# A change to a kernel

A Trainium2 kernel in raw Bass. Each change is traced through the code before it is run; then its result is given, and at the end why.

## The inputs

From the reference program:

~~~python
kernel_name = 'mk_hybrid_d1_jaxref_r8_b95f43'
~~~

The reference program's inputs, by name, type and shape:

~~~text
L0_attn_a_x: float32 [16, 256, 128]
L0_attn_a_Wq: float32 [128, 128]
L0_attn_a_Wk: float32 [128, 128]
L0_attn_a_Wv: float32 [128, 128]
L0_attn_a_Wbeta: float32 [64, 128]
L0_attn_a_bbeta: float32 [64]
L0_attn_a_Wmix: float32 [64, 128]
L0_attn_a_bmix: float32 [64]
L0_attn_a_Wout: float32 [128, 128]
L0_attn_a_bout: float32 [128]
L0_attn_a_ln_g: float32 [128]
L0_attn_a_ln_b: float32 [128]
L0_attn_b_Wq: float32 [128, 128]
L0_attn_b_bq: float32 [128]
L0_attn_b_Wk: float32 [128, 8]
L0_attn_b_bk: float32 [8]
L0_attn_b_Wv: float32 [128, 8]
L0_attn_b_bv: float32 [8]
L0_attn_b_Wo: float32 [128, 128]
L0_attn_b_bo: float32 [128]
L0_ffn_Wg: float32 [8, 128, 512]
L0_ffn_Wu: float32 [8, 128, 512]
L0_ffn_Wd: float32 [8, 512, 128]
~~~

## The kernel

This version passes the check below. Parts that the changes do not touch are left out, as marked.

~~~python
from collections import namedtuple
from contextlib import ExitStack
import numpy as np
import concourse.bass as bass
from concourse import mybir
F32 = mybir.dt.float32
F32R = mybir.dt.float32r
BF16 = mybir.dt.bfloat16
ALU = mybir.AluOpType
ACT = mybir.ActivationFunctionType
AX = mybir.AxisListType
P = 128
NSEQ, SEQ, C = 16, 256, 128
TOK = 512
SUB = TOK // P
NT = NSEQ * SEQ // TOK
SPT = TOK // SEQ
HA, DA, MA = 32, 4, 2
HB, DB = 16, 8
NE, FFN = 8, 512
FC = FFN // P
# ... lines 22 to 24 left out
NG, NJ = 4, 4
# ... lines 26 to 29 left out
HFRING = 3
WRING = 3
def constants():
# ... lines 33 to 56 left out
    for j in range(NJ):
        hi = np.zeros((P, P), np.float32)
        lo = np.zeros((P, P), np.float32)
        for g in range(NG):
            for x in range(DB):
                src = (NJ * g + j) * DB + x
# ... lines 63 to 86 left out
UNIT = NE * FC
TANH = (NT - 1) * UNIT
# ... lines 89 to 92 left out
LAG = 3
# ... lines 94 to 99 left out
BQK_TILE = 4
BQK_SLOT = a_slot(BQK_TILE) + 2
G_FIRST = a_slot(0) - 15
G_LAST = ffn_slot(2 * NT - 1) + UNIT + LAG + 2
# ... lines 104 to 128 stand in the diff
    if key[0] == "back":
        return back_cell(key[1])[2]
# ... lines 131 to 143 stand in the diff
        for name, (r, point, _) in A_CELL.items():
            put(a_slot(t) + r, point, ("a", t, name))
        for name, (r, point, _) in B_CELL.items():
            put(b_slot(t) + r, point, ("b", t, name))
# ... lines 148 to 161 left out
def after(eng, sem, n):
    if n > 0:
        eng.wait_ge(sem, n)
def program(nc, a_x, a_Wq, a_Wk, a_Wv, a_Wbeta, a_bbeta, a_Wmix, a_bmix, a_Wout, a_bout, a_ln_g, a_ln_b,
            b_Wq, b_bq, b_Wk, b_bk, b_Wv, b_bv, b_Wo, b_bo, f_Wg, f_Wu, f_Wd, consts, out):
    ctx = ExitStack()
    with ctx:
        def sb(name, shape, dt=F32):
            return ctx.enter_context(nc.sbuf_tensor(name, shape, dt))
        def sem(name):
            return ctx.enter_context(nc.semaphore(name))
        def sems(prefix, names):
            return namedtuple(prefix, names)(*[sem(f"{prefix}_{n}") for n in names.split()])
        def spread(ap, n):
# ... lines 176 to 191 stand in the diff
            at, w = CPOS[name]
            return CST[:, at:at + w]
        ident = cst("ident")
# ... lines 195 to 206 left out
        MASKB = sb("MASKB", [P, 3, P], BF16)
# ... lines 208 to 220 left out
        W = sb("W", [P, WRING, 2, 3, FFN], F32R)
        XTH = sb("XTH", [P, 2, TOK], F32R)
        XTL = sb("XTL", [P, 2, TOK], F32R)
        SG = sb("SG", [P, 2, TOK])
        HF = sb("HF", [P, HFRING, TOK])
# ... lines 226 to 231 left out
        at = {"now": arena}
# ... lines 233 to 243 left out
        WRAW = here("WRAW", s_at, 6, P)
        WT = here("WT", s_at + 4 * 768, 6, P)
# ... lines 246 to 279 left out
        KST = take("KST", TOK, dt=F32R)
        Q2 = take("Q2", 2, NJ, SEQ, dt=F32R)
        PT = take("PT", 3 * NG, TOK)
# ... lines 283 to 288 left out
        NM = take("NM", 2, 2, HB)
# ... lines 290 to 293 left out
        pr = sems("prep", "wt wtc la ones wb mask wout ba bmix bqkr bqk zero wh wl wld")
# ... lines 295 to 298 left out
        A = sems("a", "proj roped gated valued u_k u_q ex re phi_k phi_q clip scaled beta scan prod0 prod1 num den dp rc wgt rep "
                      "rs ay y xb z zsum zg zb done")
        B = sems("b", "proj roped u_q u_k hi lo v_ready v_used st_ready st_used kst_ready kst_used row_ready row_used nmh nml "
                      "q2_ready q2_used t_ready t_used pv os turn ro o ot otc out biased done")
        F = sems("f", "gate up sil half mul hh hl hlv down ys back done")
# ... lines 304 to 327 left out
        def b_tiles(g):
            return tiles(g, b_slot, -21, 35)
# ... lines 330 to 343 left out
        def consumed(key):
# ... lines 345 to 351 left out
            if kind == "a":
                if name in PROJ:
                    return proj_read(t, name)
                return {"den": (A.dp, t + 1), "rep0": (A.rs, 2 * t + 1), "rep1": (A.rs, 2 * t + 2),
# ... lines 356 to 358 left out
            if name in ("qst0", "qst1", "qst2", "qst3"):
                return B.st_used, NJ * t + int(name[3]) + 1
            if name == "kst":
                return B.kst_used, t + 1
# ... lines 363 to 370 stand in the diff
                    "ot": lambda: (B.otc, n + 1),
                    "out": lambda: (B.done, n + 1)}[name[0]]()
        def raw_load(sp, x):
# ... lines 374 to 384 left out
        def _(sp):
# ... lines 386 to 388 left out
            sp.dma_start(X[:, 0, :, :], x_tok[:, 0]).then_inc(ld.x0, 16)
# ... lines 390 to 396 left out
            sp.dma_start(X[:, 1, :, :], x_tok[:, 1]).then_inc(ld.x1, 16)
            raw_load(sp, 1)
            for n in range(2, NT):
                sp.dma_start(X[:, n, :, :], x_tok[:, n]).then_inc(ld.x, 16)
# ... lines 401 to 417 left out
            for x in range(NE, 2 * NT * NE):
# ... lines 419 to 424 left out
                if x % NE == 4 and x // NE > NT:
                    t = x // NE - NT - 1
                    sp.wait_ge(F.done, NT + t + 1)
                    sp.dma_start(o_tok[:, t], X[:, t, :, :]).then_inc(stored, 16)
            sp.wait_ge(F.done, 2 * NT)
            sp.dma_start(o_tok[:, NT - 1], X[:, NT - 1, :, :]).then_inc(stored, 16)
            sp.wait_ge(stored, 16 * NT)
        @block.gpsimd
        def _(g):
            def norm_rs(s, t, m):
                g.wait_ge(s.mv, SUB * (m + 1))
                after(g, s.rs, m)
                g.tensor_scalar(t.VE[:, :], t.MV[:, :, 1], LN_EPS, None, ALU.add).then_inc(s.ve, 1)
# ... lines 438 to 441 left out
                g.tensor_tensor(t.NM[:, :], t.MV[:, :, 0], t.RSTD[:, :], ALU.mult).then_inc(s.nm, 1)
# ... lines 443 to 518 left out
            def early(slot):
# ... lines 520 to 526 left out
                half = DB // 2
# ... lines 528 to 530 left out
                if slot == first + 1:
                    g.tensor_copy(hd(1)[:, :, 0:half], wq[:, :, half:DB]).then_inc(pr.wb, 1)
                    g.tensor_copy(hd(1)[:, :, half:DB], wq[:, :, 0:half]).then_inc(pr.wb, 1)
                if slot == first + 2:
                    g.tensor_copy(hd(2), spread(WKB[:, :], HB)).then_inc(pr.wb, 1)
                if slot == first + 3:
                    g.tensor_copy(hd(3)[:, :, 0:half], spread(WKB[:, half:DB], HB)).then_inc(pr.wb, 1)
                    g.tensor_copy(hd(3)[:, :, half:DB], spread(WKB[:, 0:half], HB)).then_inc(pr.wb, 1)
# ... lines 539 to 547 left out
                if slot == first + 6:
                    g.wait_ge(ld.masks, 16)
                    for k in range(2):
                        g.tensor_copy(MASKB[:, k, :], MRAW[:, k, :]).then_inc(pr.mask, 1)
                    g.tensor_copy(MASKB[:, 2, :], ident).then_inc(pr.mask, 1)
# ... lines 553 to 556 left out
                if slot == first + 8:
# ... lines 558 to 560 left out
                    g.tensor_copy(br(1)[:, :, 0:half], bq[:, :, half:DB]).then_inc(pr.bqkr, 1)
                    g.tensor_copy(br(1)[:, :, half:DB], bq[:, :, 0:half]).then_inc(pr.bqkr, 1)
                    g.tensor_copy(br(2), spread(BRAW[:, C:], HB)).then_inc(pr.bqkr, 1)
                    g.tensor_copy(br(3)[:, :, 0:half], spread(BRAW[:, C + half:], HB)).then_inc(pr.bqkr, 1)
                    g.tensor_copy(br(3)[:, :, half:DB], spread(BRAW[:, C:C + half], HB)).then_inc(pr.bqkr, 1)
# ... lines 566 to 584 left out
        def _(act):
            def norm_apply(s, t, m, dst, src):
                act.wait_ge(s.nb, m + 1)
                for k in range(SUB):
                    act.activation(dst[:, k, :], src(k), ACT.Identity, bias=t.NB[:, k:k + 1],
                                   scale=t.RSTD[:, k:k + 1]).then_inc(s.xn, 1)
            def gate_act(n):
# ... lines 592 to 600 stand in the diff
                act.activation(HH[:, n % HRING, :], HF[:, n % HFRING, :], ACT.Copy).then_inc(F.hh, 1)
            def evacuate(s):
                act.wait_ge(F.down, UNIT * (s + 1))
                after(act, F.back, s)
                act.activation(YS[:, :], dbank, ACT.Copy, scale=1.0 if s < NT - 1 else 0.5).then_inc(F.ys, 1)
            def ffn_hi(s, bank):
                act.wait_ge(n_f.tp, s + 1)
                after(act, F.up, UNIT * (s - 1))
                act.activation(XTH[:, s % 2, :], bank, ACT.Copy).then_inc(n_f.hi, 1)
            def in_hi(m, bank):
# ... lines 611 to 616 left out
                act.activation(XH[:, :], bank, ACT.Copy).then_inc(n_in.hi, 1)
            def weights_hi(x):
# ... lines 619 to 622 left out
                act.activation(W[:, x % WRING, 0, :, :], WS[:, x % 2, :, :], ACT.Copy).then_inc(pr.wh, 1)
            def side_a(t, r):
# ... lines 625 to 630 left out
                if r in (-7, -5):
# ... lines 632 to 634 left out
                    act.activation(TB[:, m, :], sbank[bank_of(("a", t, f"b{m}"))], ACT.Tanh, bias=BA[:, 0, m:m + 1],
                                   scale=0.5).then_inc(A.gated, 1)
                if r == -4:
                    act.wait_ge(*proj_done(t, "mx"))
                    after(act, A.wgt, t)
                    act.activation(MIX[:, :], sbank[bank_of(("a", t, "mx"))][:, 0:SEQ], ACT.Tanh, bias=BMIXD[:, 1:2],
                                   scale=0.5).then_inc(A.gated, 1)
                if r == -3:
# ... lines 643 to 646 left out
                    act.activation(EX[:, :, :], U[:, :, :], ACT.Exp).then_inc(A.ex, 1)
# ... lines 648 to 650 left out
                if r in (7, 8):
# ... lines 652 to 654 left out
                    act.activation(RS[:, m, :], sbank[bank_of(("a", t, f"rep{m}"))], ACT.Copy).then_inc(A.rs, 1)
# ... lines 656 to 658 left out
                if r == 30:
                    after(act, n_f.tp, t)
                    norm_apply(n_f, TF, t, XNF, lambda k: X[:, t, k, :])
# ... lines 662 to 673 stand in the diff
                    if t < 2:
                        act.wait_ge(A.zsum, NT - 1 + t)
                    norm_apply(n_in, TIN, NT + t, XN[:, t % 2, :, :], lambda k: X[:, t, k, :])
                if r == -18:
                    in_hi(NT + t, sbank[bank_of(("b", t, "turn"))])
                if r in (-5, -4):
# ... lines 680 to 682 left out
                    act.activation(QKH[:, i, :], QK[:, i, :], ACT.Copy).then_inc(B.hi, 1)
                for j, at in enumerate((-3, -2, -2, -1)):
                    if r == at:
                        act.wait_ge(B.st_ready, NJ * t + j + 1)
                        after(act, B.q2_ready, 4 * t)
# ... lines 688 to 709 stand in the diff
                        act.wait_ge(B.ot, n + 1)
                        after(act, B.out, n)
                        act.activation(OT[:, :], sbank[bank_of(("b", t, ("ot", b)))][:, 0:2 * C], ACT.Copy).then_inc(B.otc, 1)
                if r == 32:
                    after(act, n_f.tp, NT + t)
                    norm_apply(n_f, TF, NT + t, XNF, lambda k: X[:, t, k, :])
                if r == 34:
                    ffn_hi(NT + t, sbank[bank_of(("b", t, "fturn"))])
# ... lines 718 to 724 stand in the diff
            act.wait_ge(pr.bmix, 2)
            for slot in range(G_FIRST, G_LAST + 1):
                for s in range(2 * NT):
                    if slot == ffn_slot(s) + UNIT + LAG:
                        evacuate(s)
# ... lines 730 to 735 stand in the diff
                for t, r in a_tiles(slot):
                    side_a(t, r)
                for t, r in b_tiles(slot):
# ... lines 739 to 743 left out
                if slot == a_slot(NT - 1) + 11:
                    act.wait_ge(pr.zero, 2)
                    act.activation(VF[:, :, DB], ONES[:, 0:SUB], ACT.Copy).then_inc(pr.zero, 1)
                if slot == BQK_SLOT + 1:
                    act.wait_ge(pr.bqk, 1)
                    act.activation(BQK[:, :], abank[:, 0:4], ACT.Copy).then_inc(pr.bqk, 1)
        @block.tensor
        def _(pe):
            SQ, SL, SK, SKL, SKONE, SID = 0, 1, 2 * NJ, 2 * NJ + 1, 2 * NJ + 2, 2 * NJ + 3
            def split_product(dst, wh, wl, xh, xl, start=True, stop=True):
                pe.matmul(dst, wh, xh, start=start, stop=False)
                pe.matmul(dst, wh, xl, start=False, stop=False)
                return pe.matmul(dst, wl, xh, start=False, stop=stop)
            def gate(n):
                s, x, cols = n // UNIT, n // FC, slice(n % FC * P, (n % FC + 1) * P)
                if n % UNIT == 0:
# ... lines 760 to 780 stand in the diff
                low_done(pe, n)
                if n % UNIT == 0:
                    after(pe, F.ys, s)
                w = x % WRING
                split_product(dbank, W[:, w, 0, 2, cols], W[:, w, 1, 2, cols], HH[:, n % HRING, :],
                              HL[:, n % HRING, :], start=(n % UNIT == 0),
                              stop=(n % UNIT == UNIT - 1)).then_inc(F.down, 1)
            def turn(s, m, dst, src):
# ... lines 789 to 797 left out
            def project(t, name, dst):
                pe.wait_ge(n_in.lo, t + 1)
                if name == "mx":
                    for b in range(SPT):
                        cols = slice(b * SEQ, (b + 1) * SEQ)
# ... lines 803 to 817 left out
            def denominators(t, dst):
# ... lines 819 to 825 left out
                x.then_inc(A.den, 1)
# ... lines 827 to 832 left out
            def project_z(t, dst):
                pe.wait_ge(A.y, t + 1)
                for k in range(SUB):
                    cols = slice(k * P, (k + 1) * P)
                    x = pe.matmul(dst[:, cols], Y[:, cols], WOUT[:, :], start=True, stop=True)
                x.then_inc(A.z, 1)
            def a_cell(t, name, dst):
# ... lines 840 to 847 left out
                elif name == "z":
                    project_z(t, dst)
                elif name == "fturn":
                    turn(n_f, t, dst, XNF)
            def rows(t, b, i):
                if (b, i) == (0, 0):
                    pe.wait_ge(B.kst_used, t + 1)
# ... lines 855 to 899 stand in the diff
                for g in range(NG):
                    x = pe.matmul(r3(dst[g * RG:(g + 1) * RG, :], 2)[:, :, P:SEQ], VF[:, 2 * b + 1, :],
                                  r3(PT[:, g, z * SEQ:(z + 1) * SEQ], 2), start=False, stop=True,
                                  skip_group_check=True)
                x.then_inc(B.pv, 1)
            def turn_sums(n, a, dst):
                pe.wait_ge(B.os, 2 * (n + 1))
                for j in range(NJ):
                    at = (j % 2) * SEQ + a * P
                    m = pe.transpose(dst[:, j * P:(j + 1) * P], OS[:, j // 2, at:at + P], ident)
                m.then_inc(B.turn, 1)
            def turn_out(n, dst):
# ... lines 912 to 915 left out
                m.then_inc(B.ot, 1)
# ... lines 917 to 932 left out
            def project_b(t, i, dst):
                pe.wait_ge(n_in.lo, NT + t + 1)
                split_product(dst, WBH[:, i, :], WBL[:, i, :], XH[:, :], XL[:, :]).then_inc(B.proj, 1)
# ... lines 936 to 979 left out
            def side(slot, point):
# ... lines 981 to 983 left out
                for key in CELLS.get((slot, point), []):
# ... lines 985 to 989 left out
                    elif key[0] == "a":
                        a_cell(key[1], key[2], dst)
                    else:
                        b_cell(key[1], key[2], dst)
            pe.wait_ge(ld.tables, 16)
            pe.wait_ge(ld.wa, 96)
            for k in range(6):
                w = P if k in (0, 1, 2, 5) else HA * MA
                src = WRAW[0:w, k, :]
# ... lines 999 to 1005 stand in the diff
            pe.wait_ge(pr.la, 19)
            pe.wait_ge(pr.wout, 2)
            pe.wait_ge(pr.ones, 2)
            pe.wait_ge(pr.ba, 2)
            for slot in range(G_FIRST, G_LAST + 1):
                n = unit_of(slot)
                if n is not None:
# ... lines 1013 to 1021 left out
                if slot == BQK_SLOT:
                    pe.wait_ge(pr.bqkr, 6)
                    pe.wait_ge(A.ay, 2 * BQK_TILE)
                    for k in range(4):
                        m = pe.matmul(abank[:, k:k + 1], BQKR[:, k, :], ONES[0:1, 0:1], start=True, stop=True)
                    m.then_inc(pr.bqk, 1)
                if slot == b_slot(0) - 15:
                    pe.wait_ge(ld.sel, 16)
                    pe.wait_ge(ld.bb, 48)
                    pe.wait_ge(pr.mask, 3 + SUB)
                    pe.wait_ge(pr.wb, 10)
                    pe.wait_ge(pr.zero, 3)
# ... lines 1034 to 1040 stand in the diff
                after(v, s.mv, SUB * m)
                for i in range(SUB):
                    v.bn_stats(t.ST[:, i, :], src(i)).then_inc(s.st, 1)
                v.wait_ge(s.st, SUB * (m + 1))
                after(v, s.nm, m)
                for i in range(SUB):
                    v.bn_aggr(t.MV[:, i, :], t.ST[:, i, :]).then_inc(s.mv, 1)
            def norm_lo(s, m, src, hi, lo):
                v.wait_ge(s.hi, m + 1)
                v.tensor_tensor(lo, src, hi.bitcast(F32), ALU.subtract).then_inc(s.lo, 1)
# ... lines 1051 to 1057 stand in the diff
                v.tensor_tensor(HL[:, n % HRING, :], HF[:, n % HFRING, :], HH[:, n % HRING, :].bitcast(F32),
                                ALU.subtract).then_inc(F.hlv, 1)
            def hidden(n):
                low_done(v, n - HFRING)
                gated = SG[:, n % 2, :]
                if n >= TANH:
                    v.wait_ge(F.half, n - TANH + 1)
# ... lines 1065 to 1071 stand in the diff
                v.tensor_tensor(x, x, by_sub(bank), ALU.add).then_inc(F.done, 1)
            def rope_part(t, k, name, table, dst):
                v.wait_ge(*proj_done(t, name))
                after(v, (A.u_k, A.u_q)[k], t)
                after(v, A.y, t)
                v.tensor_tensor(seqs(dst), seqs(sbank[bank_of(("a", t, name))]), spread(cst(table), SPT),
                                ALU.mult).then_inc(A.roped, 1)
            def phi(t, k):
# ... lines 1080 to 1083 left out
                v.scalar_tensor_tensor(KV[:, 4, :] if k == 0 else PQ[:, :], EX[:, k, :], 1.0, U[:, k, :],
                                       ALU.min, ALU.add).then_inc((A.phi_k, A.phi_q)[k], 1)
            def keyed(t, c):
# ... lines 1087 to 1089 left out
                v.tensor_tensor(KV[:, c, :], KV[:, 4, :], sbank[bank_of(("a", t, f"v{c}"))],
                                ALU.mult).then_inc(A.valued, 1)
            def scan(t, m, c):
# ... lines 1093 to 1096 left out
                v.tensor_tensor_scan(S[:, m, c, :], BETA[:, m, :], KV[:, c, :], 0.0, ALU.mult,
                                     ALU.add).then_inc(A.scan, 1)
            def product(t, c):
                v.wait_ge(A.scan, 10 * t + SCANS.index((0, c)) + 1)
                v.wait_ge(A.phi_q, t + 1)
                v.tensor_tensor(S[:, 0, c, :], S[:, 0, c, :], PQ[:, :], ALU.mult).then_inc(A.prod0, 1)
            def weighted(t, m):
# ... lines 1104 to 1106 left out
                v.tensor_tensor(AY[:, m, :], RS[:, m, :], abank, ALU.mult).then_inc(A.ay, 1)
            def side_a(t, r):
# ... lines 1109 to 1137 left out
                if r == 4:
                    v.wait_ge(A.den, t + 1)
                    v.tensor_scalar(DP[:, :], sbank[bank_of(("a", t, "den"))][:, 0:SEQ], DEN_EPS, None,
                                    ALU.add).then_inc(A.dp, 1)
                    v.wait_ge(A.dp, t + 1)
                    v.reciprocal(RC[:, :], DP[:, :]).then_inc(A.rc, 1)
                if r == 5:
                    v.wait_ge(A.rc, t + 1)
                    v.wait_ge(*proj_read(t, "mx"))
                    after(v, A.rep, 2 * t)
                    v.scalar_tensor_tensor(WGT[:, :], MIX[:, :], 1.0, RC[:, :], ALU.add,
                                           ALU.mult).then_inc(A.wgt, 1)
# ... lines 1150 to 1153 left out
                if r == 21:
# ... lines 1155 to 1157 left out
                    v.tensor_tensor(Z[:, :, :], XN[:, t % 2, :, :], by_sub(sbank[bank_of(("a", t, "z"))]),
                                    ALU.add).then_inc(A.zsum, 1)
                if r == 22:
                    v.wait_ge(A.zsum, t + 1)
                    norm_stats(n_z, TZ, t, lambda i: Z[:, i, :])
                if r == 28:
                    v.wait_ge(A.done, t + 1)
# ... lines 1165 to 1180 stand in the diff
                after(v, B.q2_ready, 2 * (n - 1))
                dst = lambda a, r: NMP[:, b, a, :, :].rearrange("p j (g r) -> p g j r", g=NG)[:, :, :, r]
                src = lambda a: NM[:, b, a, :].rearrange("p (g j) -> p g j", g=NG)
                for a in range(2):
                    v.tensor_copy(dst(a, 3 * DB), src(a)).then_inc(B.nmh, 1)
                v.wait_ge(B.nmh, 2 * (n + 1))
                for a in range(2):
                    v.tensor_tensor(dst(a, 3 * DB + 1), src(a), dst(a, 3 * DB).bitcast(F32),
                                    ALU.subtract).then_inc(B.nml, 1)
            def gather_sums(n, a, bank):
                v.wait_ge(B.turn, 2 * n + a + 1)
# ... lines 1192 to 1197 left out
                v.tensor_tensor(OB[:, a, :, :, :], acc[:, :, :, 0:DB], ro, ALU.mult).then_inc(B.o, 1)
            def residual_b(t, b):
                v.wait_ge(B.out, SPT * t + b + 1)
                v.wait_ge(B.biased, t + 1)
                xs = X[:, t, 2 * b:2 * b + 2, :]
                bank = sbank[bank_of(("b", t, ("out", b)))]
                v.tensor_tensor(xs, xs, bank[:, 0:2 * C].rearrange("p (a c) -> p a c", a=2),
                                ALU.add).then_inc(B.done, 1)
            def rope_b(t, k, name, table, dst, bias):
                v.wait_ge(*bproj_done(t, name))
                after(v, (B.u_q, B.u_k)[k], t)
                v.scalar_tensor_tensor(seqs(dst), seqs(sbank[bank_of(("b", t, name))]), bias, spread(cst(table), SPT),
                                       ALU.add, ALU.mult).then_inc(B.roped, 1)
# ... lines 1211 to 1214 left out
            def copy_v(t):
                src = sbank[bank_of(("b", t, "v"))][:, 0:SUB * DB].rearrange("p (s c) -> p s c", s=SUB)
                v.wait_ge(B.v_ready, t + 1)
                after(v, B.pv, 4 * t)
                v.tensor_tensor(VF[:, :, 0:DB], src, spread(BV[:, :], SUB), ALU.add).then_inc(B.v_used, 1)
            def side_b(t, r):
# ... lines 1221 to 1231 left out
                if r == -6:
                    rope_b(t, 1, "k", "cos_b", B1[:, 1, :], BQK[:, 2:3])
                    rope_b(t, 1, "ks", "sin_b", B2[:, 1, :], BQK[:, 3:4])
                if r == -4:
                    copy_v(t)
                    split_b(t, 0)
                if r == -3:
# ... lines 1239 to 1250 stand in the diff
                    norm_stats(n_f, TF, NT + t, lambda i: X[:, t, i, :])
                if r == 34:
                    norm_lo(n_f, NT + t, sbank[bank_of(("b", t, "fturn"))], XTH[:, t % 2, :], XTL[:, t % 2, :])
# ... lines 1254 to 1256 left out
            v.wait_ge(pr.wtc, 6)
# ... lines 1258 to 1265 left out
            for c in range(DA):
                v.tensor_copy(dh(4 + c), spread(hd(2)[:, c, :], DA)).then_inc(pr.la, 1)
            for m in range(MA):
                hm = WT[:, 3, 0:HA * MA].rearrange("p (h m) -> p m h", m=MA)
                v.tensor_copy(dh(8 + m), spread(hm[:, m, :], DA)).then_inc(pr.la, 1)
# ... lines 1271 to 1279 left out
            v.tensor_scalar(WOUT[:, :], WT[:, 5, :], 0.5, None, ALU.mult).then_inc(pr.wout, 1)
            v.wait_ge(pr.ba, 2)
            v.tensor_tensor(BMIXD[:, 0:1], BA[:, 1, 0:1], BA[:, 1, 1:2], ALU.subtract).then_inc(pr.bmix, 1)
            v.wait_ge(pr.bmix, 1)
            v.tensor_scalar(BMIXD[:, 1:2], BMIXD[:, 0:1], cst("sign"), None, ALU.mult).then_inc(pr.bmix, 1)
# ... lines 1285 to 1302 stand in the diff
                    side_b(t, r)
                for s in range(2 * NT):
                    if slot == ffn_slot(s) + back_cell(s)[0]:
                        residual(s, sbank[bank_of(("back", s))])
# ... lines 1307 to 1340 left out
~~~

## The check

Each version is built for the chip and then run in the instruction-level simulator with its race detector on. The run must end, and the outputs must be finite and agree with the reference within bounds. A version can fail by a data race, a semaphore race, a deadlock, NaN or inf, wrong values, a read of memory that it has not written, or a refusal by the build. The simulator fills memory that was never written with NaN and refuses most reads of bytes that still belong to an earlier tile.

## Change 1, to the kernel above

~~~diff
--- before.py
+++ after.py
@@ -104,25 +104,27 @@
 def unit_of(g):
     s = g // UNIT if g < UNIT * NT else (g - GAP) // UNIT if g >= UNIT * NT + GAP else -1
     return UNIT * s + (g - ffn_slot(s)) if 0 <= s < 2 * NT else None
-A_CELL = {"turn": (-12, 2, 2), "k": (-9, 1, 1), "ks": (-8, 1, 2), "b0": (-8, 2, 3), "q": (-7, 1, 1), "qs": (-6, 1, 2),
-          "b1": (-6, 2, 3), "mx": (-5, 1, 1), "v0": (1, 1, 1), "den": (3, 2, 2), "v1": (4, 1, 1), "v2": (6, 0, 1),
-          "rep0": (6, 1, 2), "rep1": (7, 1, 3), "v3": (8, 1, 1), "z": (20, 2, 3), "fturn": (31, 1, 3)}
+A_CELL = {"turn": (-12, 2, 1), "k": (-9, 1, 0), "ks": (-8, 1, 1), "b0": (-8, 2, 2), "q": (-7, 1, 0), "qs": (-6, 1, 1),
+          "b1": (-6, 2, 2), "mx": (-5, 1, 0), "v0": (1, 1, 0), "den": (3, 2, 1), "v1": (4, 1, 0), "v2": (6, 0, 0),
+          "rep0": (6, 1, 1), "rep1": (7, 1, 2), "v3": (8, 1, 0), "z": (20, 2, 2), "fturn": (31, 1, 2)}
 NUM_POINT = ((13, 1), (17, 1))
-B_CELL = {"turn": (-18, 1, 4), "q": (-8, 1, 1), "qs": (-8, 2, 2), "k": (-7, 1, 3), "ks": (-7, 2, 1), "v": (-5, 1, 3),
-          "qst0": (-3, 1, 1), "qst1": (-3, 2, 2), "qst2": (-2, 1, 3), "qst3": (-2, 2, 1), "kst": (-1, 1, 2),
-          ("stack", 0, 0): (7, 1, 0), ("stack", 0, 1): (7, 2, 1), ("stack", 1, 0): (13, 1, 0),
-          ("stack", 1, 1): (13, 2, 1), ("pv", 0, 0): (16, 1, 4), ("pv", 0, 1): (18, 1, 4), ("sums", 0, 0): (20, 1, 4),
-          ("sums", 0, 1): (21, 1, 4), ("pv", 1, 0): (22, 1, 4), ("pv", 1, 1): (24, 1, 4), ("ot", 0): (25, 1, 0),
-          ("out", 0): (26, 1, 0), ("sums", 1, 0): (26, 2, 4), ("sums", 1, 1): (27, 1, 0), ("ot", 1): (28, 1, 4),
-          ("out", 1): (29, 1, 4), "fturn": (33, 1, 4)}
-ROWS_AT = [[0, 2, 4], [6, 8, 10]]
-COLS_AT = [[12, 14, 16], [18, 20, 22]]
+B_CELL = {"turn": (-18, 1, 3), "q": (-8, 2, 0), "qs": (-7, 1, 1), "k": (-7, 2, 2), "ks": (-6, 1, 0), "v": (-5, 1, 1),
+          "qst0": (-3, 1, 0), "qst1": (-3, 2, 1), "qst2": (-2, 1, 2), "qst3": (-2, 2, 0), "kst": (-1, 1, 1),
+          ("stack", 0, 0): (7, 1, 3), ("stack", 0, 1): (9, 1, 3), ("stack", 1, 0): (13, 1, 3),
+          ("stack", 1, 1): (15, 1, 3), ("pv", 0, 0): (16, 2, 3), ("pv", 0, 1): (18, 1, 3), ("sums", 0, 0): (20, 1, 3),
+          ("sums", 0, 1): (21, 1, 3), ("pv", 1, 0): (22, 2, 3), ("pv", 1, 1): (24, 1, 3), ("ot", 0): (25, 1, 3),
+          ("sums", 1, 0): (26, 1, 3), ("out", 0): (27, 2, 2), ("sums", 1, 1): (27, 1, 3), ("ot", 1): (28, 1, 3),
+          ("out", 1): (29, 1, 3), "fturn": (33, 1, 3)}
+ROWS_AT = [[(0, 2), (2, 0), (3, 2), (5, 0)], [(6, 2), (8, 0), (9, 2), (11, 0)]]
+COLS_AT = [[(12, 2), (14, 0), (15, 2), (17, 0)], [(18, 2), (20, 0), (21, 2), (23, 0)]]
 for _b in range(SPT):
-    for _i in range(3):
-        B_CELL["rows", _b, _i] = (ROWS_AT[_b][_i], 2, None)
-        B_CELL["cols", _b, _i] = (COLS_AT[_b][_i], 2, None)
-BACK_CELL = (UNIT + LAG + 1, 2, 3)
-BACK_LATE = (UNIT + LAG + 1, 1, 4)
+    for _i in range(4):
+        B_CELL["rows", _b, _i] = (*ROWS_AT[_b][_i], None)
+        B_CELL["cols", _b, _i] = (*COLS_AT[_b][_i], None)
+BACK_CELL = (UNIT + LAG + 1, 2, 2)
+BACK_LATE = (UNIT + LAG + 1, 1, 3)
+THREES = [[(0, 0), (0, 1), (0, 2)], [(0, 3), (1, 0), (1, 1)], [(1, 2), (1, 3), (2, 0)], [(2, 1), (2, 2), (2, 3)]]
+MAXIMA = [1, 3, 5, 6]
 def back_cell(s):
     return BACK_CELL if s < NT - 2 else BACK_LATE
 def bank_of(key):
@@ -131,13 +133,13 @@
     if key[0] == "a":
         return A_CELL[key[2]][2]
     if key[1:] == (0, "turn"):
-        return 3
+        return 2
     return B_CELL[key[2]][2]
 def side_cells():
     found = {}
     def put(g, point, key):
         bank = bank_of(key)
-        for at in range(4) if bank is None else (bank,):
+        for at in range(3) if bank is None else (bank,):
             assert (g, point, at) not in found, (g, point, at, key)
             found[g, point, at] = key
     for t in range(NT):
@@ -176,16 +178,11 @@
             return bass.AP(ap.tensor, ap.offset, [ap.ap[0], [0, n], ap.ap[1]])
         def r3(ap, n):
             return ap.rearrange("p (a b) -> p a b", a=n)
-        gubank = ctx.enter_context(nc.psum_tensor("gubank", [P, 2, 512], F32))[:, :, :]
-        quad = ctx.enter_context(nc.psum_tensor("quad", [P, 4, 512], F32))[:, :, :]
+        fbank = [ctx.enter_context(nc.psum_tensor(f"bank{i}", [P, 512], F32))[:, :] for i in range(3)]
+        three = ctx.enter_context(nc.psum_tensor("three", [P, 3, 512], F32))[:, :, :]
         dbank = ctx.enter_context(nc.psum_tensor("dbank", [P, 512], F32))[:, :]
         abank = ctx.enter_context(nc.psum_tensor("abank", [P, 512], F32))[:, :]
-        fbank = [gubank[:, 0, :], gubank[:, 1, :], quad[:, 0, :]]
-        sbank = [*[quad[:, i, :] for i in range(4)], abank]
-        def gate_bank(n):
-            return fbank[2 * n % 3] if n < TANH else fbank[0]
-        def up_bank(n):
-            return fbank[(2 * n + 1) % 3] if n < TANH else fbank[1]
+        sbank = [*[three[:, i, :] for i in range(3)], abank]
         X = sb("X", [P, NT, SUB, C])
         CST = sb("CST", [P, C_MASK])
         def cst(name):
@@ -363,8 +360,8 @@
             if name == "v":
                 return B.v_used, t + 1
             n = SPT * t + name[1]
-            return {"rows": lambda: (B.row_used, 6 * n + 2 * name[2] + 2),
-                    "cols": lambda: (B.t_used, 6 * n + 2 * name[2] + 2),
+            return {"rows": lambda: (B.row_used, 6 * n + MAXIMA[name[2]]),
+                    "cols": lambda: (B.t_used, 4 * n + name[2] + 1),
                     "stack": lambda: (B.q2_used, 2 * n + name[2] + 1),
                     "pv": lambda: (B.os, 2 * n + name[2] + 1),
                     "sums": lambda: (B.o, 2 * n + name[2] + 1),
@@ -592,9 +589,9 @@
                 act.wait_ge(F.gate, n + 1)
                 after(act, F.mul, n - 1)
                 if n < TANH:
-                    act.activation(SG[:, n % 2, :], gate_bank(n), ACT.Silu).then_inc(F.sil, 1)
+                    act.activation(SG[:, n % 2, :], fbank[2 * n % 3], ACT.Silu).then_inc(F.sil, 1)
                 else:
-                    act.activation(SG[:, n % 2, :], gate_bank(n), ACT.Tanh, scale=0.5).then_inc(F.sil, 1)
+                    act.activation(SG[:, n % 2, :], fbank[2 * n % 3], ACT.Tanh, scale=0.5).then_inc(F.sil, 1)
             def hidden_hi(n):
                 act.wait_ge(F.mul, n + 1)
                 after(act, F.down, n - HRING + 1)
@@ -662,12 +659,9 @@
                 if r == 32:
                     ffn_hi(t, sbank[bank_of(("a", t, "fturn"))])
             def exps(n, i):
-                for h in range(2):
-                    act.wait_ge(B.t_ready, 6 * n + 2 * i + h + 1)
-                    after(act, B.pv, 2 * (n - 1) + 1 if i == 1 else 2 * n)
-                    at = NG * i + 2 * h
-                    act.activation(PT[:, at:at + 2, :], quad[:, 2 * h:2 * h + 2, :], ACT.Exp,
-                                   scale=DB ** -0.5).then_inc(B.t_used, 1)
+                act.wait_ge(B.t_ready, 4 * n + i + 1)
+                after(act, B.pv, 2 * n)
+                act.activation(PT[:, 3 * i:3 * i + 3, :], three, ACT.Exp, scale=DB ** -0.5).then_inc(B.t_used, 1)
             def side_b(t, r):
                 if r == -19:
                     after(act, n_in.tp, NT + t)
@@ -688,22 +682,19 @@
                         act.activation(QST[:, j, :], sbank[bank_of(("b", t, f"qst{j}"))], ACT.Copy).then_inc(B.st_used, 1)
                 if r == -1:
                     act.wait_ge(B.kst_ready, t + 1)
-                    after(act, B.t_ready, 12 * t)
+                    after(act, B.t_ready, 8 * t)
                     act.activation(KST[:, :], sbank[bank_of(("b", t, "kst"))], ACT.Copy).then_inc(B.kst_used, 1)
                 for b in range(SPT):
                     n = SPT * t + b
-                    for i in range(3):
-                        if r == COLS_AT[b][i] + 1:
-                            exps(n, i)
                     for z in range(2):
-                        if r == B_CELL["pv", b, z][0] + 1:
+                        if r == B_CELL["pv", b, z][0] + (B_CELL["pv", b, z][1] == 2):
                             act.wait_ge(B.pv, 2 * n + z + 1)
                             after(act, B.turn, 2 * n)
                             act.activation(OS[:, z, :], abank, ACT.Copy).then_inc(B.os, 1)
                     for h in range(2):
                         if r == B_CELL["stack", b, h][0]:
                             act.wait_ge(B.q2_ready, 2 * n + h + 1)
-                            after(act, B.t_ready, 6 * (n - 1))
+                            after(act, B.t_ready, 4 * (n - 1))
                             act.activation(Q2[:, b, 2 * h:2 * h + 2, :], r3(sbank[bank_of(("b", t, ("stack", b, h)))], 2),
                                            ACT.Copy).then_inc(B.q2_used, 1)
                     if r == B_CELL["ot", b][0]:
@@ -718,7 +709,7 @@
             for k in range(6):
                 w = P if k in (0, 1, 2, 5) else HA * MA
                 act.wait_ge(pr.wt, k + 1)
-                act.activation(WT[:, k, 0:w], [*fbank[0:2], *sbank][k][:, 0:w], ACT.Copy).then_inc(pr.wtc, 1)
+                act.activation(WT[:, k, 0:w], [*fbank, dbank, *sbank][k][:, 0:w], ACT.Copy).then_inc(pr.wtc, 1)
             act.wait_ge(pr.ba, 1)
             act.activation(BA[:, :, :], abank[:, 0:2 * MA].rearrange("p (a m) -> p a m", a=2), ACT.Copy,
                            scale=0.5).then_inc(pr.ba, 1)
@@ -730,6 +721,11 @@
                 n = unit_of(slot)
                 if n is not None:
                     gate_act(n)
+                for t, r in b_tiles(slot):
+                    for b in range(SPT):
+                        for i, (at, point) in enumerate(COLS_AT[b]):
+                            if r == at + (point == 2):
+                                exps(SPT * t + b, i)
                 n = unit_of(slot - 1)
                 if n is not None:
                     hidden_hi(n)
@@ -760,21 +756,16 @@
                     pe.wait_ge(n_f.lo, s + 1)
                 if n % FC == 0:
                     w_ready(pe, x)
-                if n > TANH:
-                    pe.wait_ge(F.half, n - TANH)
-                else:
-                    after(pe, F.mul, n if n == TANH else n - 1)
+                after(pe, F.mul, n - 1)
                 w = x % WRING
-                split_product(gate_bank(n), W[:, w, 0, 0, cols], W[:, w, 1, 0, cols], XTH[:, s % 2, :],
+                split_product(fbank[2 * n % 3], W[:, w, 0, 0, cols], W[:, w, 1, 0, cols], XTH[:, s % 2, :],
                               XTL[:, s % 2, :]).then_inc(F.gate, 1)
             def up(n):
                 s, x, cols = n // UNIT, n // FC, slice(n % FC * P, (n % FC + 1) * P)
-                if n > TANH:
-                    pe.wait_ge(F.mul, n)
-                else:
-                    after(pe, F.sil, n)
+                after(pe, F.sil, n)
+                after(pe, F.half, n - TANH)
                 w = x % WRING
-                split_product(up_bank(n), W[:, w, 0, 1, cols], W[:, w, 1, 1, cols], XTH[:, s % 2, :],
+                split_product(fbank[(2 * n + 1) % 3], W[:, w, 0, 1, cols], W[:, w, 1, 1, cols], XTH[:, s % 2, :],
                               XTL[:, s % 2, :]).then_inc(F.up, 1)
             def down(n):
                 s, x, cols = n // UNIT, n // FC, slice(n % FC * P, (n % FC + 1) * P)
@@ -855,45 +846,41 @@
                     pe.wait_ge(B.st_used, NJ * (t + 1))
                 q = [QST[g * RG:(g + 1) * RG, :, b * SEQ:(b + 1) * SEQ] for g in range(NG)]
                 ks = [KST[g * RG:(g + 1) * RG, b * SEQ:(b + 1) * SEQ] for g in range(NG)]
-                if i == 0:
-                    for j in range(NJ):
-                        for g in range(NG):
-                            pe.matmul(quad[:, g, j * P:(j + 1) * P], q[g][:, j, 0:P], ks[g][:, 0:P], start=(j == 0),
+                for at in range(0, 2 * SEQ, P):
+                    for x, (part, g) in enumerate(THREES[i]):
+                        if part == 0:
+                            pe.matmul(three[:, x, at:at + P], q[g][:, at // P, 0:P], ks[g][:, 0:P], start=(at == 0),
                                       stop=False, skip_group_check=True)
-                else:
-                    for j in range(2):
-                        for g in range(NG):
-                            pe.matmul(quad[:, g, j * SEQ:(j + 1) * SEQ], q[g][:, 2 * (i - 1) + j, P:SEQ], ks[g],
-                                      start=(j == 0), stop=False, skip_group_check=True)
-                for h in range(2):
-                    for g in (2 * h, 2 * h + 1):
-                        if i == 0:
-                            m = pe.matmul(r3(quad[:, g, :], NJ), MASKB[:, 2, :], spread(MASKB[:, 0, :], NJ),
-                                          start=False, stop=True, skip_group_check=True)
-                        else:
-                            m = pe.matmul(r3(quad[:, g, :], 2)[:, :, P:SEQ], MASKB[:, 2, :], spread(MASKB[:, 0, :], 2),
-                                          start=False, stop=True, skip_group_check=True)
-                    m.then_inc(B.row_ready, 1)
+                        elif at % SEQ == 0:
+                            pe.matmul(three[:, x, at:at + SEQ], q[g][:, 2 * (part - 1) + at // SEQ, P:SEQ], ks[g],
+                                      start=(at == 0), stop=False, skip_group_check=True)
+                for x, (part, g) in enumerate(THREES[i]):
+                    if part == 0:
+                        m = pe.matmul(r3(three[:, x, :], NJ), MASKB[:, 2, :], spread(MASKB[:, 0, :], NJ),
+                                      start=False, stop=True, skip_group_check=True)
+                    else:
+                        m = pe.matmul(r3(three[:, x, :], 2)[:, :, P:SEQ], MASKB[:, 2, :], spread(MASKB[:, 0, :], 2),
+                                      start=False, stop=True, skip_group_check=True)
+                m.then_inc(B.row_ready, 1)
             def cols(t, b, i):
                 n = SPT * t + b
                 if i == 0:
                     pe.wait_ge(B.q2_used, 2 * (n + 1))
-                for g in range(NG):
+                for x, (part, g) in enumerate(THREES[i]):
                     rg = slice(g * RG, (g + 1) * RG)
-                    key = KST[rg, b * SEQ + P:(b + 1) * SEQ] if i == 0 else KST[rg, b * SEQ:b * SEQ + P]
-                    q2 = Q2[rg, b, :, P:SEQ] if i == 0 else Q2[rg, b, 2 * (i - 1):2 * i, :]
-                    pe.matmul(quad[:, g, :], key, q2, start=True, stop=False, skip_group_check=True)
-                for h in range(2):
-                    for g in (2 * h, 2 * h + 1):
-                        if i == 0:
-                            m = pe.matmul(r3(quad[:, g, :], NJ), MASKB[:, 2, :], spread(MASKB[:, 1, :], NJ),
-                                          start=False, stop=True, skip_group_check=True)
-                        else:
-                            m = pe.matmul(r3(quad[:, g, :], 2)[:, :, 0:P], MASKB[:, 2, :], spread(MASKB[:, 1, :], 2),
-                                          start=False, stop=True, skip_group_check=True)
-                    m.then_inc(B.t_ready, 1)
+                    key = KST[rg, b * SEQ + P:(b + 1) * SEQ] if part == 0 else KST[rg, b * SEQ:b * SEQ + P]
+                    q2 = Q2[rg, b, :, P:SEQ] if part == 0 else Q2[rg, b, 2 * (part - 1):2 * part, :]
+                    pe.matmul(three[:, x, :], key, q2, start=True, stop=False, skip_group_check=True)
+                for x, (part, g) in enumerate(THREES[i]):
+                    if part == 0:
+                        m = pe.matmul(r3(three[:, x, :], NJ), MASKB[:, 2, :], spread(MASKB[:, 1, :], NJ),
+                                      start=False, stop=True, skip_group_check=True)
+                    else:
+                        m = pe.matmul(r3(three[:, x, :], 2)[:, :, 0:P], MASKB[:, 2, :], spread(MASKB[:, 1, :], 2),
+                                      start=False, stop=True, skip_group_check=True)
+                m.then_inc(B.t_ready, 1)
             def values(n, b, z, dst):
-                pe.wait_ge(B.t_used, 6 * n + 2 * z + 4)
+                pe.wait_ge(B.t_used, 4 * n + z + 3)
                 for g in range(NG):
                     pe.matmul(dst[g * RG:(g + 1) * RG, :], VF[:, 2 * b, :], PT[:, NG * (z + 1) + g, :],
                               start=True, stop=False, skip_group_check=True)
@@ -999,7 +986,7 @@
                 if k == 5:
                     pe.wait_ge(pr.wout, 1)
                     src = LA[:, 0, :]
-                pe.transpose([*fbank[0:2], *sbank][k][:, 0:w], src, ident[0:w, 0:w]).then_inc(pr.wt, 1)
+                pe.transpose([*fbank, dbank, *sbank][k][:, 0:w], src, ident[0:w, 0:w]).then_inc(pr.wt, 1)
             pe.wait_ge(ld.ba, 80)
             pe.matmul(abank[:, 0:2 * MA], cst("rep_0")[0:HA, :], BAH[:, :, :].rearrange("h a m -> h (a m)"),
                       start=True, stop=True).then_inc(pr.ba, 1)
@@ -1034,7 +1021,6 @@
                     pe.wait_ge(pr.bqk, 2)
                 if slot == b_slot(0) - 1:
                     pe.wait_ge(A.ay, 2 * NT)
-                    pe.wait_ge(F.sil, TANH)
         @block.vector
         def _(v):
             def norm_stats(s, t, m, src):
@@ -1051,7 +1037,7 @@
             def gated_half(n):
                 gated = SG[:, n % 2, :]
                 v.wait_ge(F.sil, n + 1)
-                v.scalar_tensor_tensor(gated, gated, 1.0, gate_bank(n), ALU.add, ALU.mult).then_inc(F.half, 1)
+                v.scalar_tensor_tensor(gated, gated, 1.0, fbank[2 * n % 3], ALU.add, ALU.mult).then_inc(F.half, 1)
             def hidden_lo(n):
                 v.wait_ge(F.hh, n + 1)
                 after(v, F.down, n - HRING + 1)
@@ -1065,7 +1051,7 @@
                 else:
                     v.wait_ge(F.sil, n + 1)
                 v.wait_ge(F.up, n + 1)
-                v.tensor_tensor(HF[:, n % HFRING, :], gated, up_bank(n), ALU.mult).then_inc(F.mul, 1)
+                v.tensor_tensor(HF[:, n % HFRING, :], gated, fbank[(2 * n + 1) % 3], ALU.mult).then_inc(F.mul, 1)
             def residual(s, bank):
                 v.wait_ge(F.back, s + 1)
                 x = X[:, s % NT, :, :]
@@ -1165,16 +1151,29 @@
                     norm_stats(n_f, TF, t, lambda i: X[:, t, i, :])
                 if r == 32:
                     norm_lo(n_f, t, sbank[bank_of(("a", t, "fturn"))], XTH[:, t % 2, :], XTL[:, t % 2, :])
-            def maxima(n, b, i, h):
+            def maxima(n, b, i):
                 after(v, B.nml, 2 * (n - 1))
-                v.wait_ge(B.row_ready, 6 * n + 2 * i + h + 1)
-                src = quad[:, 2 * h:2 * h + 2, :]
-                if i == 0:
-                    dst, src = NM[:, b, 0, 8 * h:8 * (h + 1)], src.rearrange("p x (j c) -> p (x j) c", j=NJ)
-                else:
-                    dst = r3(NM[:, b, 1, 8 * h:8 * (h + 1)], 2)[:, :, 2 * (i - 1):2 * i]
-                    src = src.rearrange("p x (j c) -> p x j c", j=2)
-                v.tensor_reduce(dst, src, AX.X, ALU.max, negate=True).then_inc(B.row_used, 1)
+                v.wait_ge(B.row_ready, 4 * n + i + 1)
+                x = 0
+                for part in range(3):
+                    gs = [g for at, g in THREES[i] if at == part]
+                    if not gs:
+                        continue
+                    src = three[:, x:x + len(gs), :]
+                    x += len(gs)
+                    heads = slice(NJ * gs[0], NJ * (gs[-1] + 1))
+                    if part == 0:
+                        dst, src = NM[:, b, 0, heads], src.rearrange("p x (j c) -> p (x j) c", j=NJ)
+                    else:
+                        dst = r3(NM[:, b, 1, heads], len(gs))[:, :, 2 * (part - 1):2 * part]
+                        src = src.rearrange("p x (j c) -> p x j c", j=2)
+                    v.tensor_reduce(dst, src, AX.X, ALU.max, negate=True).then_inc(B.row_used, 1)
+            def new_maxima(slot, point):
+                for t, r in b_tiles(slot):
+                    for b in range(SPT):
+                        for i, at in enumerate(ROWS_AT[b]):
+                            if at == (r - (point == 2), point):
+                                maxima(SPT * t + b, b, i)
             def split_maxima(t, b):
                 n = SPT * t + b
                 v.wait_ge(B.row_used, 6 * (n + 1))
@@ -1239,12 +1238,12 @@
                     split_b(t, 1)
                 for b in range(SPT):
                     n = SPT * t + b
-                    if r == ROWS_AT[b][2] + 2:
+                    if r == ROWS_AT[b][3][0] + 1:
                         split_maxima(t, b)
                     for a in range(2):
-                        if r == B_CELL["sums", b, a][0] + (b == 1 and a == 0):
+                        if r == B_CELL["sums", b, a][0]:
                             gather_sums(n, a, sbank[bank_of(("b", t, ("sums", b, a)))])
-                    if r == B_CELL["out", b][0]:
+                    if r == B_CELL["out", b][0] + (B_CELL["out", b][1] == 2):
                         residual_b(t, b)
                 if r == 30:
                     v.wait_ge(B.done, SPT * (t + 1))
@@ -1285,18 +1284,15 @@
             v.wait_ge(pr.la, 19)
             for slot in range(G_FIRST, G_LAST + 1):
                 n = unit_of(slot)
+                new_maxima(slot, 2)
                 if n is not None and n >= TANH:
                     gated_half(n)
+                new_maxima(slot, 0)
                 old = unit_of(slot - 2)
                 if old is not None and not on_pool(old):
                     hidden_lo(old)
                 if n is not None:
                     hidden(n)
-                for t, r in b_tiles(slot):
-                    for b in range(SPT):
-                        for i, at in enumerate(ROWS_AT[b]):
-                            if r in (at, at + 1):
-                                maxima(SPT * t + b, b, i, r - at)
                 for t, r in a_tiles(slot):
                     side_a(t, r)
                 for t, r in b_tiles(slot):
~~~

### Trace

1. The hunks in order.
- Cell tables: `A_CELL`, `B_CELL` and the back cells lose one from each bank index; rows and cols become four cells of (slot, point); `THREES` and `MAXIMA` are new.
- `bank_of` and `side_cells`: tile 0's B turn goes to bank 2; `range(3)`.
- PSUM: `fbank` is three own banks, `three` holds three banks, and `sbank` is `three` plus `abank`.
- `consumed`: new counts for `row_used` and `t_used`.
- ScalarE: `fbank[2 * n % 3]`; one exp per three banks; KST, Q2 and OS waits; WT sources; `exps` after `gate_act`.
- TensorE: gate/up banks and waits; rows, cols, values; transpose targets; one F.sil wait gone.
- VectorE: `fbank` reads; `maxima` split by part; `new_maxima` called twice; slots of split, gather and residual.

2. PSUM space and shape. 3 + 3 + 1 + 1 = 8 banks, the full 16 KiB per partition. Each matmul writes at most 512 fp32 in one bank. `exps` reads [P,3,512] and writes `PT[:, 3i:3i+3, :]`, with i = 0..3 covering 0..11 of `3 * NG` = 12. Legal.

3. FFN rotation. gate(n) writes 2n%3, whose earlier holder is up(n-2), index 2n-3. It is read by the multiply of n-2, and `after(pe, F.mul, n - 1)` covers that. up(n) writes 2n+1, held before by gate(n-1), index 2n-2. `after(pe, F.sil, n)` covers the activation, and `F.half, n - TANH` covers the half of n-1, which is increment number n-TANH. At n = TANH no half is owed, as n-1 is a Silu unit. The removed `F.sil, TANH` wait protected quad bank 0 while it doubled as `fbank[2]`; no B cell touches `fbank` now. Closed.

4. Setup transposes. k = 0..5 go to fbank 0, 1, 2, dbank, three 0, three 1, and ScalarE reads the same list. PE reaches the slot loop only after `pr.la` 19, which VectorE produces after `pr.wtc` 6. So dbank and every fbank are read before gate(0) or down(0).

5. Rows contents. i=0: part 0, g 0-2. i=1: (0,3),(1,0),(1,1). i=2: (1,2),(1,3),(2,0). i=3: (2,1..3). Part 0 writes at 0, 128, 256, 384; the other parts write at 0 and 256. `start` is set at `at == 0` only, once per bank, so `first_mm` clears no other column's bits later. Within a cell the three row groups use three different banks, so two row tiles never share one bank in that stretch; the mask matmul that follows spans all rows, as its operand is full height.

6. Maxima. Reductions per i are 1, 2, 2, 1, cumulatively 1, 3, 5, 6, which is `MAXIMA`, and `split_maxima` waits for 6(n+1). Destinations: i=0 heads 0:12; i=1 heads 12:16, then part 1 heads 0:8 columns 0:2; i=2 heads 8:16 columns 0:2 and heads 0:4 columns 2:4; i=3 heads 4:16 columns 2:4. Both halves of NM are filled once. Shapes for i=2, part 2: destination [P,1,2], source [P,1,2,256]. Correct.

7. Cols and values. The flattened `THREES` index is 4·part+g = 3i+x, so PT keeps its old meaning. values z=0 reads PT 0..7, within i = 0..2, and waits 4n+3. z=1 reads 8..11 and 0..3, and waits 4n+4. Does dropping the special i==1 pv wait cause a cycle? Every exp waits `B.pv` 2n. For b=1 the first exp is in slot 19 and pv(0,1) is at (18,1), earlier on PE. For b=0 the previous tile's pv cells are older. It closes.

8. Reuse counts. Q2[b] was last read by the cols of n-2: 4(n-1). KST: 8t, all cols of tile t-1. NM uses nml 2(n-1). OS uses turn 2n; for n=1 the copy at 23 follows sums (0,1) at (21,1). All agree with one `t_ready` per cell.

9. Rows order. (0,2) is reduced at the start of VectorE's slot 1; (2,0) is written after that and reduced in slot 2 after `gated_half`; (3,2) is reduced in slot 4; (5,0) in slot 5; split in slot 6; stack at (7,1). No PE wait points at VectorE work behind a later `F.up`. For b=1 the last reduction is slot 11, split 12, stack 13.

10. Cols order. (12,2) exp in slot 13, (14,0) in 14, (15,2) in 16, (17,0) in 17. pv at (16,2) waits for an exp in the same slot, which stands behind only `gate_act` of that slot. That needs gate(n) before point 2 on PE. PE's slot body is left out. The exp's position directly after `gate_act` fits gate being issued first; it stays a residual risk.

11. Bank 3 cells at point 1. stack 7, 9, 13, 15; next tile's turn at 14, taking a 32-slot spacing; pv (16,2), 18; sums 20, 21; pv (22,2), 24; ot 25; sums 26, 27; ot 28; out 29; fturn 33, that is 1. Each has its reader earlier: stack by ScalarE in its own slot, pv(0,0) in 17 before (18,1), sums(0,1) in 21 before (22,2), ot in 25 and sums(1,0) in 26. The turn at 14 must be read by `norm_lo` before (15,1); ScalarE's half is at r = -18, but VectorE's line is left out. A VectorE position one slot later would stand behind `hidden(15)`. This is not shown.

12. Banks 0-2 near the tile boundary. cols (23,0), q (24,2) bank 0, qs (25,1) bank 1, k (25,2) bank 2, ks (26,1) bank 0, v (27,1) bank 1, out0 (27,2) bank 2, qst0 (29,1), qst1 (29,2), qst2 (30,1), qst3 (30,2), kst (31,1), rows (32,2). k is roped at r = -6 = 26, before out0. out0 is read in 28 by `residual_b`, before qst2. v is copied at -4 = 28, before qst1. The projection order q, qs, k, ks is unchanged, so the proj counts hold.

13. Could `side_cells` assert? Point-1 residues 8 and 10..12 of bank 3 are free, and stack cells step over 8. The late back cell's residue depends on the omitted `ffn_slot` and `b_slot`; no collision follows from the printed lines. A cells keep their slots with a uniform shift.

14. Weighing. Counts, banks, shapes and reuse waits all agree. The riskiest new access is the three-bank `exps` read and PT write with pv(n,0) in the same slot, closed by `act.wait_ge(B.t_ready, 4 * n + i + 1)` and `pe.wait_ge(B.t_used, 4 * n + z + 3)`. What remains is a deadlock or an assertion hidden in omitted slot lines. The forecast is a pass.

Verdict before the run: it passes the check (chance of passing: 85 in 100).

### Result

The version passed the check. It also gave the right result on a Trainium2 chip.

## Why change 1 passed

A near version deadlocked:

~~~text
DeadlockException: Deadlock detected!
simulate(): machine quiescent with 5 timeline(s) still parked — deadlock:
  Core 0: PE waits for DVE, DVE waits for PE.
  Core 0: PE is stuck at I-10857 (EventSemaphore, just before kernel.py:896): b_o (Sem219) is 2 and must be >= 3. DVE I-19798 (TensorTensor, kernel.py:1197) would add 1, but comes 4 instructions after I-19792, where DVE is stuck; 29 more instructions would add to it.
  Core 0: DVE is stuck at I-19792 (EventSemaphore, just before kernel.py:1203): b_out (Sem222) is 0 and must be >= 1. PE I-10869 (Matmult, kernel.py:908) would add 1, but comes 10 instructions after I-10857, where PE is stuck; 15 more instructions would add to it.
[cut]
~~~

From that version to this one:

~~~diff
--- before.py
+++ after.py
@@ -1242,7 +1242,7 @@
                         split_maxima(t, b)
                     for a in range(2):
-                        if r == B_CELL["sums", b, a][0] + (b == 1 and a == 0):
+                        if r == B_CELL["sums", b, a][0]:
                             gather_sums(n, a, sbank[bank_of(("b", t, ("sums", b, a)))])
-                    if r == B_CELL["out", b][0]:
+                    if r == B_CELL["out", b][0] + (B_CELL["out", b][1] == 2):
                         residual_b(t, b)
                 if r == 30:
~~~

The easiest break is the order of VectorE's reads around slot 27. `("sums", 1, 1)` is at (27, 1) and takes bank 3 from `("sums", 1, 0)` at (26, 1), so it needs `B.o` at 2·1 + 0 + 1 = 3. `("out", 0)` is issued later, at (27, 2).

In the near version, `(b == 1 and a == 0)` put the gather of sums (1, 0) at r = 27. Without `(B_CELL["out", b][1] == 2)`, `residual_b(t, 0)` also ran at r = 27, and earlier, because the loop visits b = 0 first. The message shows both ends: PE holds at `b_o` 2, needing 3; DVE holds at `b_out` 0, needing 1. Each increment comes after the other engine's wait.

This version gathers at `B_CELL["sums", b, a][0]`, r = 26, so the third `B.o` needs nothing from slot 27. It moves the residual to r = 28, after `out` at point 2. Which edit alone would suffice is not run.

The deciding rule comes from the code and the message: an in-order stream must not wait for an increment whose producer waits on work later in that stream. The kernel before the change also gathered at r = 27, but its sums (1, 0) was at (26, 2) and `out` (0) at (26, 1) in bank 0, so `B.out` did not depend on that gather.

The trace in hindsight. The forecast was right. Step 11, with step 12, decided it: sums (1, 0) is read in slot 26, before (27, 1), and `out` (0) in slot 28. Neither step named the cycle that these slots avoid.

Step 1 is false three times. "lose one from each bank index": several B cells do not, for example `("stack", 0, 0)`, `("ot", 0)` and `("sums", 1, 1)` go from 0 to 3, and `("out", 0)` from 0 to 2. "KST, Q2 and OS waits": the OS waits are unchanged; only the slot test before them moved. "slots of split": the expression changed, but the split stays in slots 6 and 12.

Steps 9, 10, 11 and 13 rested partly on left-out lines: PE's slot body, the `norm_lo` call and the slot functions. The pass settles the doubts about a deadlock and an assertion for this build.

To carry over. When cells that share a PSUM bank move between slots and points, recheck each reader's slot and its order within the slot: no read that frees a bank may stand behind a wait for a cell that PE issues after reusing that bank.
